# A change to a kernel

A Trainium2 kernel in raw Bass. Each change is traced through the code before it is run; then its result is given, and at the end why.

## The inputs

From the reference program:

~~~python
kernel_name = 'mk_lm_tower_d1_tok_ids1024_r4_413bc0'
~~~

The reference program's inputs, by name, type and shape:

~~~text
x: int32 [8, 512]
L0_tok_embed_table: float32 [500, 256]
L0_tok_conv_w: float32 [256, 1, 31]
L0_tok_conv_b: float32 [256]
L0_attn_w_qkv: float32 [256, 3072]
L0_attn_w_out: float32 [1024, 256]
L0_attn_b_out: float32 [256]
L0_ffn_router_w: float32 [8, 256]
L0_ffn_w1: float32 [256, 3072]
L0_ffn_w2: float32 [3072, 256]
~~~

## The kernel

This version passes the check below. Parts that the changes do not touch are left out, as marked.

~~~python
from contextlib import ExitStack
from dataclasses import dataclass
from typing import Callable
import concourse.bass as bass
from concourse import mybir
F32 = mybir.dt.float32
F32R = mybir.dt.float32r
BF16 = mybir.dt.bfloat16
I32 = mybir.dt.int32
U32 = mybir.dt.uint32
ALU = mybir.AluOpType
ACT = mybir.ActivationFunctionType
AX = mybir.AxisListType.X
P = 128
BATCHES, SEQ, DIM = 8, 512, 256
TOKENS = BATCHES * SEQ
TAPS = 31
PAD = TAPS // 2
HEADS, DH = 16, 64
INNER = HEADS * DH
SCALE = DH ** -0.5
EPS = 1e-5
BLK = 32
CG = P // BLK
NBLK = SEQ // BLK
GROUPS = DIM // CG
SETS = GROUPS // 4
WIN = 2 * BLK
PITCH = 64
KC = DIM // P
TT = SEQ // P
PAIRS = INNER // P
# ... lines 33 to 39 stand in the diff
WIDTHS = [NARROW_W] * 4 + [MAXW] * 4
NARROW = sum(w == NARROW_W for w in WIDTHS)
WIDE = EXPERTS - NARROW
FC = MAXW // P
TOPK = 2
QROWS = TOKENS + P
FILLER_ROW = EXPERTS * QROWS
ROW = DIM + 2
TILES = TOKENS * TOPK // P + EXPERTS - 1
AHEAD = 2
SLOTS = 8
TABLE = -(-TILES // SLOTS) * SLOTS
FILLERS = TABLE - TOKENS * TOPK // P
TURN = 2
RING = 4
TOTAL_W = sum(WIDTHS)
@dataclass
class Programs:
    sync: Callable
    gpsimd: Callable
    scalar: Callable
    vector: Callable
    tensor: Callable
    queued: object = None
    stored: object = None
class Batch:
    def __init__(self, n, par, half):
        self.n, self.par, self.half = n, par, half
    def nth(self, per, k):
        return self.n * per + k
    def is_first(self, count):
        return self.n < count
class Dispatch:
    def __init__(self, sbuf, sem):
        self.filler = sbuf("filler", [P, ROW])
        self.filler_at = sbuf("filler_at", [P, FILLERS, 2], I32)
        self.count = sbuf("count", [P, EXPERTS])
        self.count_i = sbuf("count_i", [P, EXPERTS], I32)
        self.tiles = sbuf("tiles", [P, EXPERTS])
        self.upto = sbuf("upto", [P, EXPERTS, EXPERTS])
# ... lines 80 to 85 left out
        self.consts, self.filler_ready, self.ends_ready, self.filled, self.chain, self.ready = (sem(n) for n in (
            "table_consts", "filler_ready", "ends_ready", "filled", "table_chain", "table_ready"))
def wait_apart(engine, sem, value, passed):
    engine.wait_ge(sem, value)
    engine.sem_inc(passed, 1)
def unless_none(fn):
    def part(b, *args):
        if b is not None:
            fn(b, *args)
    return part
def head_at(a, r):
    return 4 * (a // 2) + 2 * r + a % 2
def on_all(vector):
    return vector.partition_broadcast(P)
def tower(nc, x, embeddings, conv_w, conv_b, w_qkv, w_out, b_out, router_w, w1, w2, out):
    top = ExitStack()
    with top:
        bank = [top.enter_context(nc.psum_tensor(f"bank{i}", [P, 512], F32)) for i in range(8)]
        def sem(name):
            return top.enter_context(nc.semaphore(name))
        def sbuf(stack, name, shape, dt=F32):
            return stack.enter_context(nc.sbuf_tensor(name, shape, dt))
        taps_d = nc.dram_tensor("taps_d", [DIM + 1, PITCH], F32).ap()
        h_d = nc.dram_tensor("h_d", [TOKENS, DIM], F32).ap()
        queue_d = nc.dram_tensor("queue_d", [FILLER_ROW + FILLERS * P, ROW], F32).ap()
        ident = sbuf(top, "ident", [P, P])
        base = sbuf(top, "base", [P, EXPERTS])
        base0 = sbuf(top, "base0", [P, EXPERTS])
        store = sbuf(top, "store", [P, 3, TOTAL_W])
        table = Dispatch(lambda *args: sbuf(top, *args), sem)
        w1_first = sbuf(top, "w1_first", [P, 2, EXPERTS * MAXW], F32R)
        wqk_hi, wqk_lo = (w1_first[:, n].rearrange("p (k n) -> p k n", k=KC) for n in range(2))
        with ExitStack() as early:
            second_half = sbuf(early, "second_half", [P, 2 * EXPERTS * MAXW])[:]
        w1_second = sbuf(top, "w1_second", [P, 2, EXPERTS * MAXW], F32R)
        w1_parts = (w1_first, w1_second)
        w1_hi_ready, w1_lo_ready, w1_zero = (sem(n) for n in ("w1_hi_ready", "w1_lo_ready", "w1_zero"))
        h_stored = sem("h_stored")
        loaded = [sem(f"loaded{i}") for i in range(2)]
        raw_in = [sem(f"raw_in{n}") for n in range(4)]
        with ExitStack() as attn_ctx:
            wv_t = sbuf(attn_ctx, "wv_t", [P, PAIRS, DIM])
            wo = sbuf(attn_ctx, "wo", [P, PAIRS, DIM])
            bo_all = sbuf(attn_ctx, "bo_all", [P, DIM])
            h_in = sbuf(attn_ctx, "h_in", [P, 2, TT, DIM])
# ... lines 131 to 137 stand in the diff
                       w1_parts, w1_hi_ready, w1_lo_ready, w1_zero)
        with ExitStack() as ctx:
            expert_work = experts(nc, ctx, sem, bank, ident, store, raw_in, table, queue_d, out, w1_parts, w1_lo_ready,
                                  w1_zero, attending.queued, attending.stored)
            with nc.Block() as block:
                @block.sync
                def _(sp):
                    attending.sync(sp)
                    expert_work.sync(sp)
                @block.gpsimd
                def _(pool):
                    attending.gpsimd(pool)
                    expert_work.gpsimd(pool)
                @block.scalar
                def _(act):
                    attending.scalar(act)
                    expert_work.scalar(act)
                @block.vector
                def _(dve):
                    attending.vector(dve)
                    expert_work.vector(dve)
                @block.tensor
                def _(pe):
# ... lines 161 to 167 stand in the diff
    rows = second_half.rearrange("p (i c) -> p i c", c=DIM)
    turned = sbuf("turned", [P, 4, 4, NBLK + 1, BATCHES])
    taps = sbuf("taps", [P, KC, TAPS])
    padded = sbuf("padded", [P, KC, PITCH])
    zeros = sbuf("zeros", [1, PITCH])
    windows = sbuf("windows", [P, GROUPS, WIN])
    banded = sbuf("banded", [P, 2, 16, CG, WIN])
    same_ch = sbuf("same_ch", [P, CG])
    head_rows = sbuf("head_rows", [P, 1])
    tail_rows = sbuf("tail_rows", [P, 1])
    cb_all = sbuf("cb_all", [P, DIM])
    rw = sbuf("rw", [EXPERTS, DIM])
# ... lines 180 to 192 stand in the diff
    taps_out, gathered, zeros_ready = (sem(n) for n in ("taps_out", "gathered", "zeros_ready"))
    windows_in = [sem(f"windows_in{q}") for q in range(4)]
    padded_zero, padded_ready, ident_zero, ident_ready, masks_ready = (sem(n) for n in (
        "padded_zero", "padded_ready", "ident_zero", "ident_ready", "masks_ready"))
    rows_turned, turned_ready, banded_ready, conv_done, conv_added = (sem(n) for n in (
        "rows_turned", "turned_ready", "banded_ready", "conv_done", "conv_added"))
    wqk_hi_ready, wqk_lo_ready, wv_turned, wv_copied = (sem(n) for n in (
        "wqk_hi_ready", "wqk_lo_ready", "wv_turned", "wv_copied"))
    def load_windows(eng, q):
        width = 16 * PITCH
# ... lines 203 to 208 stand in the diff
            parts.append((src[:, INNER:].rearrange("p (j r x d) -> p r j x d", r=2, x=2, d=DH)[:, r],
                          dst[:, INNER:].rearrange("p (j x r d) -> p r j x d", r=2, x=2, d=DH)[:, r]))
        return parts
    with nc.Block() as block:
        @block.sync
        def _(sp):
            sp.dma_start(ids[:], x).then_inc(ids_in, 16)
            sp.dma_start(taps[:], conv_w.rearrange("(p a) o k -> p a (o k)", a=KC)).then_inc(taps_in, 16)
            sp.wait_ge(zeros_ready, 1)
            sp.dma_start(taps_d[DIM:DIM + 1, :], zeros[:]).then_inc(taps_out, 16)
            sp.wait_ge(padded_ready, 1)
            sp.dma_start(taps_d[0:DIM, :].rearrange("(p a) j -> p a j", a=KC), padded[:]).then_inc(taps_out, 16)
            sp.wait_ge(taps_out, 32)
            load_windows(sp, 0)
            load_windows(sp, 1)
            sp.dma_start(wv, w_qkv.rearrange("(k p) n -> p k n", p=P)[:, :, 2 * INNER:3 * INNER]
                         ).then_inc(wv_in, 16)
# ... lines 226 to 231 stand in the diff
                    sp.dma_start(wo[DH * r:DH * r + DH, c::2],
                                 w_out.rearrange("(j r c e) n -> r c e j n", r=2, c=2, e=DH)[r, c]
                                 ).then_inc(wo_in, 16)
            sp.dma_start(bo_all[:], on_all(b_out)).then_inc(wo_in, 16)
            sp.wait_ge(wo_in, 80)
            sp.wait_ge(conv_added, SETS)
            for b in range(2):
                sp.dma_start(h_in[:, b], stored_h(store, b).rearrange("s (i t c) -> s i t c", t=TT, c=DIM)
                             ).then_inc(loaded[b], 16)
        @block.gpsimd
        def _(pool):
            nc.gpsimd.memset(ident[:], 0.0).then_inc(ident_zero, 1)
            pool.wait_ge(ident_zero, 1)
            nc.gpsimd.affine_select(out=ident[:], in_=ident[:], compare_op=ALU.not_equal, fill=1.0, base=0,
                                    pattern=[[-1, P]], channel_multiplier=1).then_inc(ident_ready, 1)
            nc.gpsimd.iota(word_no[:], [[P, VC]], base=0, channel_multiplier=1,
                           allow_small_or_imprecise_dtypes=True).then_inc(word_no_ready, 1)
            pool.wait_ge(ids_in, 16)
            for i in range(GATHERED):
                pool.indirect_dma_start(out=rows[:, BLK - 1 - i, :], out_offset=None, in_=embeddings,
                                        in_offset=bass.IndirectOffsetOnAxis(ap=ids[:, i:i + 1].bitcast(U32), axis=0)
                                        ).then_inc(gathered, 16)
            for k in range(KC):
                pool.wait_ge(wqk_hi_ready, k + 1)
                for (src, high), (_, low) in zip(by_rows(wqk[:, k], wqk_hi[:, k]), by_rows(wqk[:, k], wqk_lo[:, k])):
                    last = nc.gpsimd.tensor_tensor(low, src, high.bitcast(F32), ALU.subtract)
# ... lines 258 to 282 stand in the diff
                    last = nc.scalar.activation(high, src, ACT.Copy)
                last.then_inc(wqk_hi_ready, 1)
            make_banded(2)
            make_banded(3)
        @block.vector
        def _(dve):
            nc.vector.memset(words[:, VC - 1], 0.0).then_inc(words_zero, 1)
            nc.vector.memset(padded[:], 0.0).then_inc(padded_zero, 1)
            nc.vector.memset(zeros[:], 0.0).then_inc(zeros_ready, 1)
            dve.wait_ge(padded_zero, 1)
            dve.wait_ge(taps_in, 16)
            nc.vector.tensor_copy(padded[:, :, PITCH - TAPS:PITCH], taps[:, :, ::-1]).then_inc(padded_ready, 1)
            dve.wait_ge(ident_ready, 1)
            nc.vector.tensor_reduce(same_ch[:], ident[:].rearrange("p (i c) -> p c i", c=CG), AX, ALU.add
                                    ).then_inc(masks_ready, 1)
            nc.vector.tensor_reduce(tail_rows[:], ident[:, P - CG * PAD:P], AX, ALU.add).then_inc(masks_ready, 1)
# ... lines 299 to 315 stand in the diff
                dst = turned[:, s % 4]
                nc.vector.tensor_copy(dst[:, :, 1:NBLK], src[:, :, 1:NBLK])
                nc.vector.tensor_scalar(dst[:, :, 0], src[:, :, 0], head_rows[:, 0:1], None, ALU.mult)
                nc.vector.tensor_scalar(dst[:, :, NBLK], src[:, :, 0], tail_rows[:, 0:1], None, ALU.mult
                                        ).then_inc(turned_ready, 1)
            def add_bias(s):
                dve.wait_ge(conv_done, s + 1)
                if s == 0:
                    dve.wait_ge(bias_in, 16)
                src = bank[4 + s % 4][:].rearrange("p (g c o) -> p g c o", g=4, c=CG)
                dst = h[:].rearrange("p o (c g) -> p g c o", c=CG)[:, 4 * s:4 * s + 4]
                bias = cb_all[:].rearrange("p (c g) -> p g c", c=CG)[:, 4 * s:4 * s + 4].unsqueeze(3
                    ).to_broadcast([P, 4, CG, BLK])
                nc.vector.tensor_tensor(dst, src, bias, ALU.add).then_inc(conv_added, 1)
            dve.wait_ge(ids_in, 16)
# ... lines 331 to 340 stand in the diff
                                      bank[n][:].rearrange("p (a k) -> p a k", a=2)).then_inc(wv_copied, 1)
# ... lines 342 to 348 stand in the diff
            for s in range(SETS):
                if s + 2 < SETS:
                    take_turned(s + 2)
                add_bias(s)
        @block.tensor
        def _(pe):
            def turn(s):
                if s >= 4:
                    pe.wait_ge(turned_ready, s - 3)
                else:
                    pe.wait_ge(wv_copied, s + 1)
                for g in range(4):
                    last = nc.tensor.transpose(bank[s % 4][:, P * g:P * g + P],
                                               rows.rearrange("p i (c g) -> p g (i c)", c=CG)[:, 4 * s + g],
                                               ident[:])
                last.then_inc(rows_turned, 1)
# ... lines 365 to 371 stand in the diff
                for g in range(4):
                    o = bank[4 + s % 4][:, P * g:P * g + P]
                    cols = turned[:, s % 4, g].rearrange("p s b -> p (s b)")
                    m = banded[:, (s // 4) % 2, 4 * (s % 4) + g]
                    nc.tensor.matmul(o, cols[:, 0:P], m[:, :, BLK:WIN], start=True, stop=False)
                    last = nc.tensor.matmul(o, cols[:, BATCHES:BATCHES + P], m[:, :, 0:BLK],
# ... lines 378 to 405 stand in the diff
                    for k in range(KC):
                        last = nc.tensor.transpose(bank[n][:, 256 * a + P * k:256 * a + P * k + P],
# ... lines 408 to 418 stand in the diff
            for s in range(SETS):
                if s + 2 < SETS:
                    turn(s + 2)
                conv(s)
def raw_piece(weights, n):
    w1, w2 = weights
    if n < KC:
        return w1.rearrange("(k p) n -> k p n", p=P)[n]
    return w2.rearrange("(h c p) n -> h p c n", p=P, h=2)[n - KC]
def raw_place(store, n):
    return store[:, n % 3] if n < KC else store[:, n % 3].rearrange("p (c n) -> p c n", n=DIM)
def stored_h(store, b):
    return store[b::BATCHES].rearrange("p a n -> p (a n)")[:, 0:BLK * DIM]
def store_h(sp, h_d, store, b):
    return sp.dma_start(h_d.rearrange("(b s o) c -> s b (o c)", b=BATCHES, o=BLK)[:, b], stored_h(store, b))
def piece(store, n, dst):
    r = store[:, n % 3]
    if n < KC:
        own = NARROW * NARROW_W
        return [(r[:, 0:own].rearrange("p (e w) -> p e w", w=NARROW_W),
                 dst[:, WIDE * MAXW:].rearrange("p (e w) -> p e w", w=MAXW)[:, :, 0:NARROW_W]),
                (r[:, own:], dst[:, 0:WIDE * MAXW])]
    r = r.rearrange("p (c n) -> p c n", n=DIM)
    if n == KC:
        return [(r[:, 0:8].rearrange("p (e c) n -> p e (c n)", c=2),
                 dst[:, WIDE * FC:].rearrange("p (e c) n -> p e (c n)", c=FC)[:, :, 0:2 * DIM]),
                (r[:, 8:12], dst[:, 0:4])]
    return [(r, dst[:, 4:WIDE * FC])]
def attend(nc, ctx, sem, bank, ident, base, base0, rw_t, w1, w2, h_d, store, h_in, loaded, h_stored, raw_in,
           table, queue_d, out, second_half, wqk_hi, wqk_lo, wv_t, wo, bo_all,
           w1_parts, w1_hi_ready, w1_lo_ready, w1_zero):
    def sbuf(name, shape, dt=F32):
        return ctx.enter_context(nc.sbuf_tensor(name, shape, dt))
    res = sbuf("res", [P, 2, TT, DIM])
    xn = sbuf("xn", [P, TT, DIM])
    xt_hi = sbuf("xt_hi", [P, 2, KC, SEQ], F32R)
    xt_lo = sbuf("xt_lo", [P, 2, KC, SEQ], F32R)
    q = second_half.rearrange("p (b t n) -> p b t n", b=2, t=TT)
    q_max = sbuf("q_max", [P, 2, 8])
    q_sum = sbuf("q_sum", [P, 2, 8])
# ... lines 459 to 491 left out
    before = sbuf("before", [P, P], BF16)
# ... lines 493 to 495 left out
    stored = [sem(f"stored{i}") for i in range(2)]
    consts_pool = sem("consts_pool")
    ln_chain, stats_ready, var_ready, rstd_ready, xn_ready = (
        sem(n) for n in ("ln_chain", "stats_ready", "var_ready", "rstd_ready", "xn_ready"))
    res_ready, qk_psum, xt_hi_ready, xt_lo_ready, q_chain = (
        sem(n) for n in ("res_ready", "qk_psum", "xt_hi_ready", "xt_lo_ready", "q_chain"))
    q_shifted, q_exp_ready, q_inv_ready, q_ready, k_max_ready = (
        sem(n) for n in ("q_shifted", "q_exp_ready", "q_inv_ready", "q_ready", "k_max_ready"))
    k_exp_ready, k_psum, k_ready, tail_chain, tail_psum = (
        sem(n) for n in ("k_exp_ready", "k_psum", "k_ready", "tail_chain", "tail_psum"))
    ctx_ready, g_ready, m_hi_ready, m_lo_ready, res_added = (
        sem(n) for n in ("ctx_ready", "g_ready", "m_hi_ready", "m_lo_ready", "res_added"))
    stats2_ready, var2_ready, rstd2_ready, row_ready, x2t_ready = (
        sem(n) for n in ("stats2_ready", "var2_ready", "rstd2_ready", "row_ready", "x2t_ready"))
    prob_exp_ready, counted_ready, rank_psum, slots_ready, queued = (
        sem(n) for n in ("prob_exp_ready", "counted_ready", "rank_psum", "slots_ready", "queued"))
    route_chain, logits_psum, logits_ready, dve_passed, pool_passed, pe_passed = (
        sem(n) for n in ("route_chain", "logits_psum", "logits_ready", "dve_passed", "pool_passed", "pe_passed"))
    QK_USES, Q_UNITS, TAIL_USES = 2 + 2 * TT + PAIRS, 2 * TT, 12
    LN_LINKS, Q_LINKS, TAIL_LINKS, BEST_LINKS, ROUTE_LINKS = 1, 2 * Q_UNITS, 2, 6, 15
    def qk_bank(use):
        return bank[use % 3]
    def k_bank(c):
        return bank[3 + c % 2]
    def tail_bank(use):
        return bank[5 + use % 3]
    def steps(engine, step):
        batches = [Batch(n, n % 2, n // 2) for n in range(BATCHES)]
        def at(n):
            return batches[n] if 0 <= n < BATCHES else None
        for n in range(-1, BATCHES + 2):
            step(at(n), at(n - 1), at(n + 1), at(n - 2))
    def sync(sp):
        @unless_none
        def load(b):
            if b.is_first(2):
                if b.n == 1:
                    for later in range(2, BATCHES):
                        store_h(sp, h_d, store, later).then_inc(h_stored, 16)
# ... lines 535 to 537 left out
            if b.is_first(3):
                sp.wait_ge(h_stored, 16 * (BATCHES - 2))
                for par in range(2):
                    sp.wait_ge(loaded[par], 16)
            sp.dma_start(h_in[:, b.par], h_d[b.n * SEQ:b.n * SEQ + SEQ, :].rearrange("(p t) c -> p t c", t=TT)
                         ).then_inc(loaded[b.par], 16)
            if b.is_first(3) and b.n == 2:
                for n in range(3):
                    sp.dma_start(raw_place(store, n), raw_piece((w1, w2), n)).then_inc(raw_in[n], 16)
                sp.wait_ge(table.filler_ready, 3)
                sp.dma_start(out[TOKENS:TOKENS + P, :], table.filler[:, 0:DIM]).then_inc(table.filled, 16)
                sp.dma_start(queue_d[FILLER_ROW:, :].rearrange("(k p) n -> p k n", p=P),
                             table.filler[:].unsqueeze(1).to_broadcast([P, FILLERS, ROW])).then_inc(table.filled, 16)
# ... lines 551 to 563 left out
        sp.dma_start(raw_place(store, 3), raw_piece((w1, w2), 3)).then_inc(raw_in[3], 16)
        sp.wait_ge(table.ends_ready, 1)
        for e in range(EXPERTS):
            at = sp.value_load(table.end_i[0:1, e:e + 1], min_val=0, max_val=FILLER_ROW)
            sp.dma_start(queue_d[bass.ds(at, P), :], table.filler[:]).then_inc(table.filled, 16)
    def gpsimd(pool):
# ... lines 570 to 583 left out
        nc.gpsimd.memset(table.upto[:], 1.0).then_inc(table.consts, 1)
# ... lines 585 to 587 left out
        nc.gpsimd.affine_select(out=table.upto[:], in_=table.upto[:], compare_op=ALU.is_ge, fill=0.0, base=0,
# ... lines 589 to 599 left out
        def residual(b):
            pool.wait_ge(loaded[b.par], (b.half + 1) * 16)
# ... lines 602 to 606 left out
            nc.gpsimd.tensor_tensor(res[:, b.par], h_in[:, b.par],
                                    bo_all[:].unsqueeze(1).to_broadcast([P, TT, DIM]), ALU.add
# ... lines 609 to 621 left out
        def q_norm(b, u):
            pool.wait_ge(q_inv_ready, b.nth(Q_UNITS, u + 1))
            v = q[:, b.par, u // 2, 512 * (u % 2):512 * (u % 2) + 512].rearrange("p (h d) -> p h d", d=DH)
            nc.gpsimd.tensor_tensor(v, v, q_inv[:, b.par, u].unsqueeze(2).to_broadcast([P, 8, DH]), ALU.mult
# ... lines 626 to 636 left out
        def w1_pads(last):
            pool.wait_ge(qk_psum, BATCHES * QK_USES)
            pool.wait_ge(tail_psum, last.nth(TAIL_USES, 2))
            for kk in range(KC):
                for part in range(2):
                    pad = w1_parts[kk][:, part].bitcast(F32)[:, WIDE * MAXW:]
# ... lines 643 to 660 left out
    def scalar(act):
        def copy(dst, src, waits, done):
            for s, v in waits:
                act.wait_ge(s, v)
            nc.scalar.activation(dst, src, ACT.Copy).then_inc(done, 1)
# ... lines 666 to 704 left out
        def w1_high(last, kk):
# ... lines 706 to 708 left out
            for src, dst in piece(store, kk, w1_parts[kk][:, 0]):
                done = nc.scalar.activation(dst, src, ACT.Copy)
# ... lines 711 to 751 left out
    def vector(dve):
# ... lines 753 to 760 left out
        def ln_stats(b):
            dve.wait_ge(loaded[b.par], (b.half + 1) * 16)
            for t in range(TT):
                last = nc.vector.bn_stats(stats[:, t], h_in[:, b.par, t])
# ... lines 765 to 769 left out
        def ln_apply(b):
# ... lines 771 to 773 left out
            for t in range(TT):
                last = nc.vector.tensor_scalar(xn[:, t], h_in[:, b.par, t], mean_var[:, t, 0:1], rstd[:, t:t + 1],
                                               ALU.subtract, ALU.mult)
            last.then_inc(xn_ready, 1)
        @unless_none
        def xt_low(b, kk):
            dve.wait_ge(xt_hi_ready, b.nth(KC, kk + 1))
            nc.vector.tensor_tensor(xt_lo[:, b.par, kk], qk_bank(kk)[:], xt_hi[:, b.par, kk].bitcast(F32),
                                    ALU.subtract).then_inc(xt_lo_ready, 1)
        @unless_none
        def q_shift(b, u):
# ... lines 785 to 789 left out
            nc.vector.tensor_tensor(v, src, q_max[:, u % 2].unsqueeze(2).to_broadcast([P, 8, DH]), ALU.subtract
# ... lines 791 to 806 left out
        def context_take(b, n):
# ... lines 808 to 811 left out
            nc.vector.tensor_tensor(context[:, 4 * n:4 * n + 4],
                                    tail_bank(n)[:, 0:4 * DH].rearrange("p (a d) -> p a d", a=4),
                                    k_inv[:, 4 * n:4 * n + 4].unsqueeze(2).to_broadcast([P, 4, DH]), ALU.mult
                                    ).then_inc(ctx_ready, 1)
        @unless_none
        def m_low(b):
            dve.wait_ge(m_hi_ready, b.nth(1, 1))
            nc.vector.tensor_tensor(m_lo[:], tail_bank(6)[:].rearrange("p (a n) -> p a n", a=2),
                                    m_hi[:].bitcast(F32), ALU.subtract).then_inc(m_lo_ready, 1)
# ... lines 821 to 838 left out
        def ln2_apply(b):
# ... lines 840 to 842 left out
            for t in range(TT):
                last = nc.vector.tensor_scalar(row[:, t, :, 0:DIM],
                                               res[:, b.par, t].unsqueeze(1).to_broadcast([P, TOPK, DIM]),
                                               mean_var2[:, t, 0:1], rstd2[:, t:t + 1], ALU.subtract, ALU.mult)
            last.then_inc(row_ready, 1)
        @unless_none
        def route_best(b):
# ... lines 850 to 863 left out
            full = [P, TOPK * TT, EXPERTS]
            then(nc.vector.tensor_tensor(
                which[:], expert_no[:].unsqueeze(1).to_broadcast(full),
                best_atf[:].rearrange("p c t -> p (c t)").unsqueeze(2).to_broadcast(full), ALU.is_equal))
# ... lines 868 to 871 left out
        def route_slots(b):
# ... lines 873 to 878 left out
            then(nc.vector.tensor_tensor(place[:], rank[:, 0:TT], base[:].unsqueeze(1).to_broadcast(
# ... lines 880 to 884 left out
            nc.vector.tensor_tensor(row[:, :, :, DIM], best[:, :, 0:TOPK],
                                    top_sum[:].unsqueeze(2).to_broadcast([P, TT, TOPK]), ALU.mult)
            then(nc.vector.tensor_copy(row[:].bitcast(I32)[:, :, :, DIM + 1],
                                       token_no[:].unsqueeze(2).to_broadcast([P, TT, TOPK])))
# ... lines 889 to 897 left out
        def w1_low(last, kk):
            dve.wait_ge(w1_hi_ready, kk + 1)
            hi, lo = (piece(store, kk, w1_parts[kk][:, part]) for part in range(2))
            for (src, high), (_, dst) in zip(hi, lo):
                done = nc.vector.tensor_tensor(dst, src, high.bitcast(F32), ALU.subtract)
# ... lines 903 to 950 left out
        space, at = x2_t[:].rearrange("p k n -> p (k n)"), [0]
        def taken(rows, n):
            at[0] += n
            return space[0:rows, at[0] - n:at[0]]
# ... lines 955 to 959 left out
        chained(nc.vector.tensor_tensor(table.count[:], base[:], base0[:], ALU.subtract))
# ... lines 961 to 967 left out
        chained(nc.vector.tensor_tensor(upto_tiles, table.upto[:], table.tiles[:].unsqueeze(1).to_broadcast(
            [P, EXPERTS, EXPERTS]), ALU.mult))
        chained(nc.vector.tensor_reduce(table.end[:], upto_tiles, AX, ALU.add))
        full = [1, TABLE, EXPERTS]
        chained(nc.vector.tensor_tensor(passed, table.end[0:1].unsqueeze(1).to_broadcast(full),
                                     table.tile_no[:].unsqueeze(2).to_broadcast(full), ALU.is_le))
        chained(nc.vector.tensor_reduce(expert_f, passed, AX, ALU.add))
        chained(nc.vector.tensor_tensor(passed, passed, table.tiles[0:1].unsqueeze(1).to_broadcast(full),
                                        ALU.mult))
        chained(nc.vector.tensor_reduce(start_f, passed, AX, ALU.add))
        chained(nc.vector.tensor_tensor(start_f, table.tile_no[:], start_f, ALU.subtract))
# ... lines 979 to 995 left out
    def tensor(pe):
        pe.wait_ge(consts_pool, 9)
        def first(b):
            return b.is_first(1)
        def qk_free(b, use):
            prev = use - 3
            if prev < 0:
                if first(b):
# ... lines 1004 to 1015 left out
        def tail_free(b, use):
            prev = use - 3
            if prev < 0 and first(b):
# ... lines 1019 to 1022 left out
        def xt(b, kk):
            pe.wait_ge(xn_ready, b.nth(1, 1))
            qk_free(b, kk)
            for t in range(TT):
                last = nc.tensor.transpose(qk_bank(kk)[:, P * t:P * t + P], xn[:, t, P * kk:P * kk + P], ident[:])
# ... lines 1028 to 1036 left out
        def q_unit(b, u):
# ... lines 1038 to 1042 left out
            split_product(qk_bank(2 + u)[:], [
                (xt_hi[:, b.par, kk, t:t + P], xt_lo[:, b.par, kk, t:t + P],
                 wqk_hi[:, kk, c:c + 512], wqk_lo[:, kk, c:c + 512]) for kk in range(KC)]
            ).then_inc(qk_psum, 1)
        @unless_none
        def k_unit(b, c):
            qk_free(b, 10 + c)
            w = slice(INNER + P * c, INNER + P * c + P)
            split_product(qk_bank(10 + c)[:], [
                (wqk_hi[:, kk, w], wqk_lo[:, kk, w], xt_hi[:, b.par, kk], xt_lo[:, b.par, kk])
                for kk in range(KC)]).then_inc(qk_psum, 1)
        @unless_none
        def k_turn(b, c):
            pe.wait_ge(k_exp_ready, b.nth(PAIRS, c + 1))
            if c >= 2 or not first(b):
                pe.wait_ge(k_ready, b.nth(PAIRS, c - 1))
            for t in range(TT):
                last = nc.tensor.transpose(k_bank(c)[:, P * t:P * t + P], k_exps[:, c % 2, P * t:P * t + P],
                                           ident[:])
# ... lines 1062 to 1077 left out
        def g_of(b, n):
# ... lines 1079 to 1082 left out
            for i in range(2):
                for x in range(2):
                    for r in range(2):
                        a = 4 * n + 2 * i + x
                        last = nc.tensor.matmul(
                            tail_bank(2 + 2 * n + r)[DH * x:DH * x + DH, DIM * i:DIM * i + DIM],
                            context[DH * r:DH * r + DH, a], wo[DH * r:DH * r + DH, a], start=True, stop=True,
# ... lines 1090 to 1092 left out
        def m_of(b):
            pe.wait_ge(g_ready, b.nth(4, 4))
            tail_free(b, 6)
            for kk in range(KC):
                for a in range(PAIRS):
                    last = nc.tensor.matmul(tail_bank(6)[:, DIM * kk:DIM * kk + DIM],
                                            wv_t[:, a, P * kk:P * kk + P], g[:, a],
# ... lines 1100 to 1114 left out
        def x2_turn(b):
            pe.wait_ge(row_ready, b.nth(1, 1))
            for kk in range(KC):
                tail_free(b, 9 + kk)
                for t in range(TT):
                    last = nc.tensor.transpose(tail_bank(9 + kk)[:, P * t:P * t + P],
                                               row[:, t, 0, P * kk:P * kk + P], ident[:])
                last.then_inc(tail_psum, 1)
        @unless_none
        def router(b):
            pe.wait_ge(x2t_ready, b.nth(KC, KC))
            tail_free(b, 11)
            for kk in range(KC):
                for t in range(TT):
                    last = nc.tensor.matmul(tail_bank(11)[COLS * t:COLS * t + COLS, 2 * P:3 * P], rw_t[:, kk],
# ... lines 1130 to 1133 left out
        def router_turn(b):
            pe.wait_ge(logits_ready, b.nth(1, 1))
            nc.tensor.transpose(tail_bank(11)[:, 0:P], logits_t, ident[:]).then_inc(tail_psum, 1)
        @unless_none
        def ranks(b):
            pe.wait_ge(counted_ready, b.nth(1, 1))
            for t in range(TT + 1):
                o = tail_bank(11)[:, P + EXPERTS * t:P + EXPERTS * t + EXPERTS]
                terms = [(every, s) for s in range(t)] + [(before, t)] * (t < TT)
                for n, (a, s) in enumerate(terms):
# ... lines 1144 to 1185 left out
def experts(nc, ctx, sem, bank, ident, store, raw_in, table, queue_d, out, w1_parts, w1_lo_ready, w1_zero, queued, stored):
    def sbuf(name, shape, dt=F32):
        return ctx.enter_context(nc.sbuf_tensor(name, shape, dt))
    w2_hi = sbuf("w2_hi", [P, EXPERTS * FC, DIM], F32R)
    w2_lo = sbuf("w2_lo", [P, EXPERTS * FC, DIM], F32R)
    rows = sbuf("queue_rows", [P, SLOTS, ROW])
# ... lines 1192 to 1199 left out
    rows_in = [sem(f"rows_in{i}") for i in range(SLOTS)]
    pads_zero = sem("pads_zero")
    w2_hi_ready, w2_lo_ready, x_turned, x_hi_ready, x_lo_ready, up_done, relu_ready, act_ready = (sem(n) for n in (
        "w2_hi_ready", "w2_lo_ready", "x_turned", "x_hi_ready", "x_lo_ready", "up_done", "relu_ready", "act_ready"))
    act_turned, a_hi_ready, a_lo_ready, down_done, y_ready, may_add = (sem(n) for n in (
        "act_turned", "a_hi_ready", "a_lo_ready", "down_done", "y_ready", "may_add"))
    row_used, sp_passed = (sem(n) for n in ("row_used", "sp_passed"))
    added = [sem(f"added{i}") for i in range(RING)]
# ... lines 1208 to 1215 left out
    def all_turns(engine, step):
        words = []
        for first in range(0, TILES + AHEAD, TURN):
            if first % SLOTS == 0 and first < TILES:
                words.append(engine.value_load(table.word_of[0:1, first // SLOTS:first // SLOTS + 1], min_val=0,
                                               max_val=EXPERTS ** SLOTS - 1))
            oldest = max(first - AHEAD, 0)
            with engine.If(((words[oldest // SLOTS] >> (3 * (oldest % SLOTS))) & (EXPERTS - 1)) < WIDE):
                for j in range(first, first + TURN):
                    step(words, j // SLOTS, j % SLOTS, MAXW)
            with engine.Else():
                for j in range(first, first + TURN):
                    step(words, j // SLOTS, j % SLOTS, NARROW_W)
    def sync(sp):
# ... lines 1230 to 1234 left out
        def load(j, at):
            if j >= SLOTS:
                sp.wait_ge(row_used, j - SLOTS + 1)
            sp.dma_start(rows[:, j % SLOTS], queue_d[bass.ds(at, P), :]).then_inc(rows_in[j % SLOTS], 16)
# ... lines 1239 to 1256 left out
    def gpsimd(pool):
# ... lines 1258 to 1268 left out
        for r, s in enumerate(added):
            pool.wait_ge(s, 16 * len(range(r, TILES, RING)))
    def scalar(act):
        def w2_high(n):
            act.wait_ge(raw_in[n], 16)
            for src, dst in piece(store, n, w2_hi):
                last = nc.scalar.activation(dst, src, ACT.Copy)
            last.then_inc(w2_hi_ready, 1)
        def x_high(j, u):
            need(act, x_turned, j + 1)
            need(act, up_done, j - 1)
            nc.scalar.activation(x_hi[:, u % 2], bank[u % 2][:, 0:DIM], ACT.Copy).then_inc(x_hi_ready, 1)
        def take_relu(j, u, width):
            need(act, up_done, j + 1)
            need(act, act_ready, j - 1)
            nc.scalar.activation(relu[:, u % 2, 0:width], bank[2 + u % 2][:, 0:width], ACT.Relu
                                 ).then_inc(relu_ready, 1)
        def act_high(j, u, width):
            need(act, act_turned, j + 1)
            need(act, down_done, j - 1)
            nc.scalar.activation(a_hi[:, u % 2, 0:width], bank[4 + u % 2][:, 0:width], ACT.Copy
                                 ).then_inc(a_hi_ready, 1)
        def take_y(turn, u):
            need(act, down_done, turn * SLOTS + u + 1)
            need(act, added[u % RING], adds_before(turn, u) * 16)
            nc.scalar.activation(y[:, u % RING], bank[6 + u % 2][:, 0:DIM], ACT.Copy).then_inc(y_ready, 1)
        def step(words, turn, u, width):
# ... lines 1296 to 1311 left out
    def vector(dve):
        def w2_low(n):
            dve.wait_ge(w2_hi_ready, n - 1)
            for (src, hi), (_, dst) in zip(piece(store, n, w2_hi), piece(store, n, w2_lo)):
                last = nc.vector.tensor_tensor(dst, src, hi.bitcast(F32), ALU.subtract)
            last.then_inc(w2_lo_ready, 1)
        def x_low(j, u):
            need(dve, x_hi_ready, j + 1)
            nc.vector.tensor_tensor(x_lo[:, u % 2], bank[u % 2][:, 0:DIM], x_hi[:, u % 2].bitcast(F32),
                                    ALU.subtract).then_inc(x_lo_ready, 1)
        def take_token(turn, u):
            need(dve, added[u % RING], adds_before(turn - 1, u + RING) * 16)
            nc.vector.tensor_copy(token_at[:, u:u + 1], rows[:, u, DIM + 1:ROW].bitcast(U32)
                                  ).then_inc(row_used, 1)
        def square(j, u, width):
            need(dve, relu_ready, j + 1)
            need(dve, act_turned, j - 1)
            nc.vector.scalar_tensor_tensor(out=act_w[:, u % 2, 0:width], in0=relu[:, u % 2, 0:width],
                                           scalar=rows[:, u, DIM:DIM + 1], in1=relu[:, u % 2, 0:width],
                                           op0=ALU.mult, op1=ALU.mult).then_inc(act_ready, 1)
        def act_low(j, u, width):
            need(dve, a_hi_ready, j + 1)
            nc.vector.tensor_tensor(a_lo[:, u % 2, 0:width], bank[4 + u % 2][:, 0:width],
                                    a_hi[:, u % 2, 0:width].bitcast(F32), ALU.subtract).then_inc(a_lo_ready, 1)
        def step(words, turn, u, width):
# ... lines 1337 to 1351 left out
    def tensor(pe):
        def x_turn(j, u, slot, turn):
            need(pe, rows_in[slot], (turn + 1) * 16)
            need(pe, x_lo_ready, j - 1)
            for k in range(KC):
                last = nc.tensor.transpose(bank[u % 2][:, P * k:P * k + P], rows[:, slot, P * k:P * k + P],
                                           ident[:])
# ... lines 1359 to 1366 left out
        def up(j, u, e, width):
# ... lines 1368 to 1370 left out
            split_product(bank[2 + u % 2][:, 0:width], [
# ... lines 1372 to 1374 left out
        def act_turn(j, u, width):
            need(pe, act_ready, j + 1)
            need(pe, a_lo_ready, j - 1)
            for f in range(width // P):
                last = nc.tensor.transpose(bank[4 + u % 2][:, P * f:P * f + P], act_w[:, u % 2, P * f:P * f + P],
                                           ident[:])
            last.then_inc(act_turned, 1)
        def down(j, u, e, width):
# ... lines 1383 to 1386 left out
            at = [bass.ds(e * (FC * DIM) + f * DIM, DIM) for f in range(chunks)]
            split_product(bank[6 + u % 2][:, 0:DIM], [
                (a_hi[:, u % 2, P * f:P * f + P], a_lo[:, u % 2, P * f:P * f + P], hi[:, at[f]], lo[:, at[f]])
                for f in range(chunks)], 3 * chunks).then_inc(down_done, 1)
        def expert_at(words, j):
            return (words[j // SLOTS] >> (3 * (j % SLOTS))) & (EXPERTS - 1)
        def step(words, turn, u, width):
            j = turn * SLOTS + u
            if j < TILES:
                up(j, u, expert_at(words, j), width)
# ... lines 1397 to 1403 left out
            if 2 <= j <= TILES + 1:
                down(j - 2, u, expert_at(words, j - 2), width)
# ... lines 1406 to 1414 left out
def kernel(**inputs):
# ... lines 1416 to 1420 left out
    for name in _INS:
# ... lines 1422 to 1426 left out
        args.append(nc.dram_tensor(f"in_{name}", a.shape, mybir.dt.from_np(a.dtype), kind="ExternalInput").ap())
# ... lines 1428 to 1431 left out
~~~

## The check

Each version is built for the chip and then run in the instruction-level simulator with its race detector on. The run must end, and the outputs must be finite and agree with the reference within bounds. A version can fail by a data race, a semaphore race, a deadlock, NaN or inf, wrong values, a read of memory that it has not written, or a refusal by the build. The simulator fills memory that was never written with NaN and refuses most reads of bytes that still belong to an earlier tile.

## Change 1, to the kernel above

~~~diff
--- before.py
+++ after.py
@@ -33,7 +33,8 @@
 COLS = P // TT
 VOCAB = 500
 VC = -(-VOCAB // P)
-PICKED = 10
+PICKED = 14
+HOTS = 12
 GATHERED = BLK - PICKED
 EXPERTS = 8
 NARROW_W, MAXW = 256, 512
@@ -131,7 +132,7 @@
             rw_t = sbuf(attn_ctx, "rw_t", [P, KC, COLS])
             with ExitStack() as conv_ctx:
                 convolve(nc, conv_ctx, sem, bank, ident, x, embeddings, conv_w, conv_b, w_qkv, w_out, b_out,
-                         taps_d, store, h_in, loaded, router_w, rw_t, second_half, wqk_hi, wqk_lo, wv_t, wo, bo_all)
+                         taps_d, store, h_in, loaded, router_w, rw_t, w1_first, second_half, wqk_hi, wqk_lo, wv_t, wo, bo_all)
             with ExitStack() as ctx:
                 attending = attend(nc, ctx, sem, bank, ident, base, base0, rw_t, w1, w2, h_d, store, h_in, loaded, h_stored, raw_in,
                        table, queue_d, out, second_half, wqk_hi, wqk_lo, wv_t, wo, bo_all,
@@ -161,7 +162,7 @@
                     attending.tensor(pe)
                     expert_work.tensor(pe)
 def convolve(nc, ctx, sem, bank, ident, x, embeddings, conv_w, conv_b, w_qkv, w_out, b_out,
-             taps_d, store, h_in, loaded, router_w, rw_t, second_half, wqk_hi, wqk_lo, wv_t, wo, bo_all):
+             taps_d, store, h_in, loaded, router_w, rw_t, w1_first, second_half, wqk_hi, wqk_lo, wv_t, wo, bo_all):
     def sbuf(name, shape, dt=F32):
         return ctx.enter_context(nc.sbuf_tensor(name, shape, dt))
     ids = sbuf("ids", [P, BLK], I32)
@@ -180,13 +181,17 @@
     h = store[:].rearrange("p a n -> p (a n)")[:, 0:BLK * DIM].rearrange("p (o c) -> p o c", c=DIM)
     wqk = sbuf("wqk", [P, KC, 2 * INNER])
     wv = h_in[:].rearrange("p b t c -> p (b t c)").rearrange("p (k n) -> p k n", k=KC)
-    spare = store[:].rearrange("p a n -> p (a n)")
-    words = spare[:, 0:VC * DIM].rearrange("p (k c) -> p k c", k=VC)
-    hot = spare[:, VC * DIM:VC * DIM + 2 * VC * P].rearrange("p (n k t) -> p n k t", n=2, k=VC)
+    words = store[:].rearrange("p a n -> p (a n)")[:, 0:VC * DIM].rearrange("p (k c) -> p k c", k=VC)
+    spare = w1_first[:].rearrange("p a n -> p (a n)")
+    words_hi, words_lo = (spare[:, n * VC * DIM:(n + 1) * VC * DIM].rearrange("p (k c) -> p k c", k=VC)
+                          for n in range(2))
+    hot = spare[:, 2 * VC * DIM:2 * VC * DIM + HOTS * VC * P].rearrange("p (n k t) -> p n k t", n=HOTS, k=VC)
+    touched = sbuf("touched", [1, PITCH])
     ids_f = sbuf("ids_f", [P, BLK])
     word_no = sbuf("word_no", [P, VC])
     words_zero, words_in, ids_ready, word_no_ready, ids_spread, hot_ready, picked_psum, picked = (sem(n) for n in (
         "words_zero", "words_in", "ids_ready", "word_no_ready", "ids_spread", "hot_ready", "picked_psum", "picked"))
+    words_hi_ready, words_lo_ready = (sem(n) for n in ("words_hi_ready", "words_lo_ready"))
     ids_in, taps_in, bias_in, wqk_in, wv_in, wo_in = (sem(n) for n in (
         "ids_in", "taps_in", "bias_in", "wqk_in", "wv_in", "wo_in"))
     rw_in, rw_turned, rw_copied = (sem(n) for n in ("rw_in", "rw_turned", "rw_copied"))
@@ -203,6 +208,8 @@
         src = bass.AP(taps_d.tensor, 16 * q * PITCH, [[1, BLK], [GROUPS * PITCH, CG], [1, width]])
         eng.dma_start(windows[:, 16 * q:16 * q + 16, :].rearrange("p g w -> p (g w)"), src
                       ).then_inc(windows_in[q], 16)
+    def spread_at(n):
+        return bank[4 + (n + 2) // 4][:, P * ((n + 2) % 4):P * ((n + 2) % 4) + P]
     def by_rows(src, dst):
         parts = [(src[:, 0:INNER], dst[:, 0:INNER])]
         for r in range(2):
@@ -226,6 +233,8 @@
             sp.dma_start(rw[:], router_w).then_inc(rw_in, 16)
             sp.dma_start(cb_all[:], on_all(conv_b)).then_inc(bias_in, 16)
             sp.wait_ge(gathered, 16 * GATHERED)
+            load_windows(sp, 2)
+            load_windows(sp, 3)
             sp.dma_start(wqk[:], w_qkv.rearrange("(k p) n -> p k n", p=P)[:, :, 0:2 * INNER]).then_inc(wqk_in, 16)
             for r in range(2):
                 for c in range(2):
@@ -258,25 +267,44 @@
                 last.then_inc(wqk_lo_ready, 1)
         @block.scalar
         def _(act):
-            act.wait_ge(words_zero, 1)
             whole = VOCAB // P
             act.dma_start(words[:, 0:whole], embeddings[0:whole * P].rearrange("(k p) c -> p k c", p=P)
                           ).then_inc(words_in, 16)
+            act.wait_ge(words_zero, 1)
             act.dma_start(words[0:VOCAB - whole * P, whole], embeddings[whole * P:VOCAB]).then_inc(words_in, 16)
-            act.wait_ge(taps_out, 32)
-            load_windows(act, 2)
-            load_windows(act, 3)
-            def make_banded(q):
-                act.wait_ge(windows_in[q], 16)
-                if q >= 2:
-                    act.wait_ge(conv_done, 4 * (q - 1))
-                for c in range(CG):
+            act.wait_ge(zeros_ready, 1)
+            nc.scalar.activation(touched[:], zeros[:], ACT.Copy)
+            def make_banded(q, first=0, upto=CG):
+                if first == 0:
+                    act.wait_ge(windows_in[q], 16)
+                    if q >= 2:
+                        act.wait_ge(conv_done, 4 * (q - 1))
+                for c in range(first, upto):
                     last = nc.scalar.activation(banded[:, q % 2, :, c, :], windows[:, 16 * q:16 * q + 16, :],
                                                 ACT.Copy, scale=same_ch[:, c:c + 1])
-                last.then_inc(banded_ready, 1)
+                if upto == CG:
+                    last.then_inc(banded_ready, 1)
+            def take_picked(pair):
+                act.wait_ge(picked_psum, pair + 1)
+                at = PICKED - 2 - 2 * pair
+                nc.scalar.activation(rows[:, at:at + 2, :], bank[pair][:].rearrange("p (n c) -> p n c", n=2),
+                                     ACT.Copy).then_inc(picked, 1)
+            act.wait_ge(words_in, 32)
+            for n in range(2):
+                nc.scalar.activation(words_hi[:, 2 * n:2 * n + 2], words[:, 2 * n:2 * n + 2], ACT.Copy
+                                     ).then_inc(words_hi_ready, 1)
+            take_picked(0)
+            take_picked(1)
             act.wait_ge(masks_ready, 3)
-            make_banded(0)
-            make_banded(1)
+            make_banded(0, 0, 2)
+            take_picked(2)
+            make_banded(0, 2)
+            take_picked(3)
+            make_banded(1, 0, 2)
+            take_picked(4)
+            make_banded(1, 2)
+            take_picked(5)
+            take_picked(6)
             act.wait_ge(wqk_in, 16)
             for k in range(KC):
                 for src, high in by_rows(wqk[:, k], wqk_hi[:, k]):
@@ -299,17 +327,18 @@
             nc.vector.tensor_reduce(head_rows[:], ident[:, 0:P - CG * PAD], AX, ALU.add).then_inc(masks_ready, 1)
             dve.wait_ge(masks_ready, 3)
             def take_hot(n):
-                dve.wait_ge(ids_spread, n + 1)
-                if n >= 2:
-                    dve.wait_ge(picked_psum, n - 1)
+                dve.wait_ge(ids_spread, (n + 2) // 4 + 1)
+                if n >= HOTS:
+                    dve.wait_ge(picked_psum, (n - HOTS) // 2 + 1)
                 full = [P, VC, P]
-                nc.vector.tensor_tensor(hot[:, n % 2], bank[5 + n % 2][:, 0:P].unsqueeze(1).to_broadcast(full),
+                nc.vector.tensor_tensor(hot[:, n % HOTS], spread_at(n).unsqueeze(1).to_broadcast(full),
                                         word_no[:].unsqueeze(2).to_broadcast(full), ALU.is_equal
                                         ).then_inc(hot_ready, 1)
-            def take_picked(n):
-                dve.wait_ge(picked_psum, n + 1)
-                nc.vector.tensor_copy(rows[:, PICKED - 1 - n, :], bank[7 if n % 2 else 4][:, 0:DIM]
-                                      ).then_inc(picked, 1)
+            def split_words(n):
+                dve.wait_ge(words_hi_ready, n + 1)
+                k = slice(2 * n, 2 * n + 2)
+                nc.vector.tensor_tensor(words_lo[:, k], words[:, k], words_hi[:, k].bitcast(F32), ALU.subtract
+                                        ).then_inc(words_lo_ready, 1)
             def take_turned(s):
                 dve.wait_ge(rows_turned, s + 1)
                 src = bank[s % 4][:].rearrange("p (g s b) -> p g s b", g=4, s=NBLK)
@@ -331,10 +360,10 @@
             nc.vector.tensor_copy(ids_f[:], ids[:]).then_inc(ids_ready, 1)
             dve.wait_ge(word_no_ready, 1)
             take_hot(0)
-            for n in range(PICKED):
-                if n + 1 < PICKED:
-                    take_hot(n + 1)
-                take_picked(n)
+            split_words(0)
+            split_words(1)
+            for n in range(1, PICKED):
+                take_hot(n)
             for n in range(4):
                 dve.wait_ge(wv_turned, n + 1)
                 nc.vector.tensor_copy(wv_t[:, 2 * n:2 * n + 2, :],
@@ -342,7 +371,7 @@
             dve.wait_ge(rw_turned, 1)
             nc.vector.memset(rw_t[:, :, EXPERTS:COLS], 0.0).then_inc(rw_copied, 1)
             nc.vector.tensor_copy(rw_t[:, :, 0:EXPERTS],
-                                  bank[4][:, 0:KC * EXPERTS].rearrange("p (k e) -> p k e", k=KC)
+                                  bank[7][:, 0:KC * EXPERTS].rearrange("p (k e) -> p k e", k=KC)
                                   ).then_inc(rw_copied, 1)
             take_turned(0)
             take_turned(1)
@@ -365,7 +394,7 @@
             def conv(s):
                 pe.wait_ge(turned_ready, s + 1)
                 pe.wait_ge(banded_ready, s // 4 + 1)
-                if s == 0:
+                if s == 3:
                     pe.wait_ge(rw_copied, 2)
                 if s >= 4:
                     pe.wait_ge(conv_added, s - 3)
@@ -378,28 +407,30 @@
                                             start=False, stop=True)
                 last.then_inc(conv_done, 1)
             def spread(n):
-                if n >= 2:
-                    pe.wait_ge(hot_ready, n - 1)
                 i = GATHERED + n
-                nc.tensor.matmul(bank[5 + n % 2][:, 0:P], ids_f[:, i:i + 1].to_broadcast([P, P]), ident[:],
-                                 start=True, stop=True).then_inc(ids_spread, 1)
+                last = nc.tensor.matmul(spread_at(n), ids_f[:, i:i + 1].to_broadcast([P, P]), ident[:],
+                                        start=True, stop=True)
+                if n % 4 == 1 or n == PICKED - 1:
+                    last.then_inc(ids_spread, 1)
             def pick(n):
                 pe.wait_ge(hot_ready, n + 1)
-                if n >= 2:
-                    pe.wait_ge(picked, n - 1)
-                for k in range(VC):
-                    last = nc.tensor.matmul(bank[7 if n % 2 else 4][:, 0:DIM], hot[:, n % 2, k], words[:, k],
-                                            start=(k == 0), stop=(k == VC - 1))
-                last.then_inc(picked_psum, 1)
+                upper = DIM * (1 - n % 2)
+                for part, words_part in enumerate((words_hi, words_lo)):
+                    if n == 0:
+                        pe.wait_ge(words_lo_ready if part else words_hi_ready, 2)
+                    for k in range(VC):
+                        last = nc.tensor.matmul(bank[n // 2][:, upper:upper + DIM], hot[:, n % HOTS, k],
+                                                words_part[:, k], start=(part == 0 and k == 0),
+                                                stop=(part == 1 and k == VC - 1))
+                if n % 2:
+                    last.then_inc(picked_psum, 1)
             pe.wait_ge(ident_ready, 1)
             pe.wait_ge(ids_ready, 1)
-            spread(0)
-            spread(1)
-            pe.wait_ge(words_in, 32)
+            for n in range(PICKED):
+                spread(n)
             for n in range(PICKED):
                 pick(n)
-                if n + 2 < PICKED:
-                    spread(n + 2)
+            pe.wait_ge(picked, 4)
             pe.wait_ge(wv_in, 16)
             for n in range(4):
                 for a in range(2):
@@ -408,11 +439,11 @@
                                                    wv[:, k, P * (2 * n + a):P * (2 * n + a) + P], ident[:])
                 last.then_inc(wv_turned, 1)
             pe.wait_ge(rw_in, 16)
-            pe.wait_ge(picked, PICKED)
             for k in range(KC):
-                last = nc.tensor.transpose(bank[4][:, EXPERTS * k:EXPERTS * k + EXPERTS], rw[:, P * k:P * k + P],
+                last = nc.tensor.transpose(bank[7][:, EXPERTS * k:EXPERTS * k + EXPERTS], rw[:, P * k:P * k + P],
                                            ident[0:EXPERTS, 0:EXPERTS])
             last.then_inc(rw_turned, 1)
+            pe.wait_ge(picked, PICKED // 2)
             pe.wait_ge(gathered, 16 * GATHERED)
             turn(0)
             turn(1)
~~~

### Trace

**1. Hunks in order.**
- `PICKED` 10→14, `HOTS` = 12, so `GATHERED` = 18.
- `w1_first` is passed into `convolve`.
- `words` stays in `store`. `words_hi`, `words_lo` and `hot` (12 slots) move into `w1_first` (F32R). New: `touched`, `words_hi_ready`, `words_lo_ready`.
- `spread_at(n)` packs four spreads into a bank, banks 4 to 7.
- SP loads windows 2 and 3 after `gathered`.
- ScalarE: the `words_zero` wait moves, a dummy Copy is added, `make_banded` is split, `take_picked(pair)` moves here, `words_hi` is written here.
- VectorE: new waits in `take_hot`, new `split_words`, the `rw_t` copy reads bank 7.
- TensorE: the `rw_copied` wait moves to `s == 3`; all spreads run first; `pick(n)` writes `bank[n // 2]`; waits `picked` ≥ 4 and ≥ 7; the `rw` transposes go to bank 7.

**2. Layout.** `w1_first` holds 2·8·512 = 8192 elements a partition. VC = 4. `words_hi` is [0, 1024), `words_lo` [1024, 2048), `hot` 12·512 = 6144 elements, [2048, 8192). It fits exactly. `wqk_hi` is [0, 4096) and `wqk_lo` [4096, 8192), so all three new names alias them. SBUF grows only by `touched`, 256 bytes.

**3. `words` loads.** The memset covers `words[:, 3]`. The first DMA writes chunks 0 to 2, disjoint from it; the second writes `words[0:116, 3]` behind `words_zero`. ScalarE reads behind `words_in` ≥ 32, the full count of both DMAs. Partitions 116 to 127 of chunk 3 are zero, and ScalarE waited on `words_zero` itself. `split_words(n)` inherits this through `words_hi_ready`. `touched` reads `zeros` behind `zeros_ready` and nothing reads it.

**4. Spreads.** n = 0, 1 → bank 4 columns 256, 384; n = 2..5 → bank 5; 6..9 → bank 6; 10..13 → bank 7. `ids_spread` rises at n = 1, 5, 9, 13 (13 % 4 = 1, a single increment), total 4. `take_hot(n)` waits for (n+2)//4 + 1: 1 for n = 0, 2 for n = 2..5, 4 for n = 13. Each wait covers its whole bank, so no read meets a spread into the same bank. The Trainium skill, "PSUM — Partial Sum Buffer", states that a first matmul clears written-bits and leaves data, and that matmuls complete in program order; four `start=True` spreads in a bank keep their values.

**5. Picks against spread banks.** Do picks overwrite spreads still being read? Pair p writes bank p, p = 0..6, with no `picked` wait.
- Bank 4: `pick(8)` waits `hot_ready` ≥ 9; its readers are `take_hot(0)`, `(1)`. Done.
- Bank 5: `pick(10)` waits ≥ 11; readers 2..5. Done.
- Bank 6: `pick(12)` waits ≥ 13; readers 6..9. Done.

Inside a bank, `pick(2p)` runs all eight matmuls into columns 256:512 before `pick(2p+1)` starts columns 0:256, so two groups are never open together. `take_picked(p)` reads only after the odd pick's increment.

**6. Slots of `hot`.** n = 12 reuses slot 0 and waits `picked_psum` ≥ 1, which follows picks 0 and 1. n = 13 reuses slot 1 and waits (13−12)//2 + 1 = 1. Both readers are complete, and those picks need only `hot_ready` ≥ 2, so no cycle forms.

**7. Row indices.** Token i belongs in row 31 − i; n gives i = 18 + n, row 13 − n. Pair 0: `at` = 12; columns 0:256 hold n = 1 → row 12, columns 256:512 hold n = 0 → row 13. Pair 6: `at` = 0; n = 13 → row 0, n = 12 → row 1. The gathers fill rows 31 to 14. All 32 rows are written, and `turn(0)` follows `picked` ≥ 7 and `gathered` ≥ 288.

**8. Aliasing with `wqk_hi`, `wqk_lo`.** ScalarE writes `wqk_hi` after `take_picked(6)`, whose wait `picked_psum` ≥ 7 follows every read of `words_hi`, `words_lo` and `hot` by TensorE. VectorE's read of `words_hi` precedes `words_lo_ready` ≥ 2, which `pick(0)` waits on; the `hot` writes precede `hot_ready` ≥ 14. ScalarE's own `words_hi` writes are behind the same chain. GpSimd writes `wqk_lo` behind `wqk_hi_ready` ≥ k+1 and so inherits `picked_psum` ≥ 7.

**9. Banks 0 to 3.** The `wv` transposes write `bank[n]` behind `picked` ≥ 4; one engine increments it in order, so pairs 0..3 have been read out.

**10. Bank 7.** The `rw` transposes lost their `picked` wait. The last reader is `take_hot(13)`, and `pick(13)` waited `hot_ready` ≥ 14 earlier on TensorE. VectorE copies behind `rw_turned`. `conv(3)` writes `bank[4 + 3]` and carries the `rw_copied` ≥ 2 wait. `conv(0..2)` write banks 4 to 6, last read by `take_picked(4..6)`, covered by `picked` ≥ 7.

**11. Cycles.** ScalarE: `words_hi` → `take_picked(0)` needs picks 0, 1, which need `hot_ready` and `words_lo_ready`; VectorE produces these behind `words_hi_ready` and `ids_spread`, both unblocked. `make_banded(0)`, `(1)` need windows 0, 1, issued by SP before `gathered`. `banded_ready` rises once a q, on the `upto == CG` call; the second call skips the `windows_in` wait already passed on that queue. Windows 2, 3 follow `taps_out` ≥ 32 on SP, and `make_banded(2)` waits on `windows_in[2]`. No wait is left unmet.

**12. `h` over `words`.** `add_bias` overwrites `store`; it follows `conv_done`, hence `picked` ≥ 7, hence the split reads.

**13. Values.** `hot` is 0 or 1, exact in any format; hi + lo rebuilds the embedding row, accumulated in one group from `start=(part == 0 and k == 0)`. Each id matches one (k, partition), and the zero rows add nothing.

**14. Operand legality.** The pick matmul has both operands F32R, 128×128 stationary, 256 output columns in one bank. `words_hi` is written by a ScalarE Copy and `words_lo` by a VectorE subtract, both as F32R, each element before its first read. New in kind is `is_equal` writing an F32R destination, with one PSUM input and one SBUF input, which meets the one-PSUM-input rule. Whether a compare may write float32r, the Trainium skill does not say; the dtype is four bytes at aligned offsets, and no printed line forbids it.

**15. Weighing.** No fault follows from the printed lines. The riskiest new access is the `wqk_hi` write over `words_hi` and `hot`, closed by `act.wait_ge(picked_psum, pair + 1)` at pair 6; next is the reuse of bank 7, closed by `hot_ready` ≥ 14 and `rw_copied` ≥ 2 at `s == 3`. The remaining doubt is the F32R compare output at build time. The forecast is a pass.

Verdict before the run: it passes the check (chance of passing: 85 in 100).

### Result

The version passed the check. It also gave the right result on a Trainium2 chip.

## Why change 1 passed

A near version failed with a data race:

~~~text
PsumBankConflict: PSUM bank conflict (core 0): DVE READ(bank4) and the earlier PE WRITE(bank4) both use PSUM bank 4, partitions 0-31, and nothing orders them: the earlier instruction is PE instruction #4 and engine DVE is only synchronized with PE instructions through #1.
Prior Instruction I-367 :  PE Matmult out=[dt.float32@bank4_set+384:[[512, 128], [1, 128]]] in=[dt.float32@ident_set:[[128, 128], [1, 128]], dt.float32@ids_f_set+21:[[32, 128], [0, 128]]] start_tensor_calc=True stop_tensor_calc=True tile_size=(128, 128) tile_position=(0, 0)  update:S[ids_spread]++1
[cut]
~~~

From that version to this one:

~~~diff
--- before.py
+++ after.py
@@ -210,5 +210,5 @@
                       ).then_inc(windows_in[q], 16)
     def spread_at(n):
-        return bank[4 + n // 4][:, P * (n % 4):P * (n % 4) + P]
+        return bank[4 + (n + 2) // 4][:, P * ((n + 2) % 4):P * ((n + 2) % 4) + P]
     def by_rows(src, dst):
         parts = [(src[:, 0:INNER], dst[:, 0:INNER])]
@@ -328,5 +328,5 @@
             dve.wait_ge(masks_ready, 3)
             def take_hot(n):
-                dve.wait_ge(ids_spread, n + 1)
+                dve.wait_ge(ids_spread, (n + 2) // 4 + 1)
                 if n >= HOTS:
                     dve.wait_ge(picked_psum, (n - HOTS) // 2 + 1)
@@ -409,6 +409,8 @@
             def spread(n):
                 i = GATHERED + n
-                nc.tensor.matmul(spread_at(n), ids_f[:, i:i + 1].to_broadcast([P, P]), ident[:],
-                                 start=True, stop=True).then_inc(ids_spread, 1)
+                last = nc.tensor.matmul(spread_at(n), ids_f[:, i:i + 1].to_broadcast([P, P]), ident[:],
+                                        start=True, stop=True)
+                if n % 4 == 1 or n == PICKED - 1:
+                    last.then_inc(ids_spread, 1)
             def pick(n):
                 pe.wait_ge(hot_ready, n + 1)
~~~

The likeliest break was packing several spread matmuls into one PSUM bank while VectorE reads that bank. The rule comes from the Trainium skill, "PSUM — Partial Sum Buffer": two engines on one bank and quadrant collide even at disjoint columns, so the guard goes by bank.

The near version guarded by address. `bank[4 + n // 4]` put spreads 0 to 3 in bank 4, each incremented `ids_spread`, and `take_hot(n)` waited for `n + 1`. The message's earlier instruction, I-367, writes `bank4_set+384` from `ids_f_set+21`: i = 18 + 3, column 128·3, which is `spread(3)`, PE instruction #4. VectorE was synchronized only through #1, so the reader is likely `take_hot(0)`, reading columns 0:128. By that page the two accesses raise a collision error on a chip if they overlap in time (not run).

This version increments only `if n % 4 == 1 or n == PICKED - 1`, at n = 1, 5, 9, 13, the last spread into banks 4, 5, 6, 7 under `spread_at`. `dve.wait_ge(ids_spread, (n + 2) // 4 + 1)` gives 1 for n = 0, 1 and 4 for n = 10 to 13, so each read follows every spread into its bank. Later picks into banks 4, 5, 6 first wait for `hot_ready` ≥ 9, 11, 13, past each bank's last VectorE reader.

The trace in hindsight. Step 4 decided it: "Each wait covers its whole bank", with increments recounted at n = 1, 5, 9, 13. Step 5 closed the reuse of banks 4 to 6. Step 6 is wrong in one clause: picks 0 and 1 do not need only `hot_ready` ≥ 2, since `pick(0)` also waits for `words_hi_ready` and `words_lo_ready` ≥ 2. Its conclusion holds, because both `split_words` calls precede `take_hot(12)` on VectorE, and step 11 traces those waits. Step 15 ranked the `wqk_hi` alias and bank 7 as riskiest and left out the reads of a bank still being filled with spreads, where the near version failed. The build and the chip result settle the doubt of steps 14 and 15: `is_equal` into an F32R destination was accepted and gave right values. Step 13 assumed that the F32R high and low parts rebuild the row; the result bears it out. No step rested on left-out lines.

To carry over. When several matmul outputs are packed into one PSUM bank and another engine reads any of them, check that the reader's wait is met only by the last matmul into that bank, or that every later matmul into it waits for the reader, since disjoint columns of one bank and quadrant still collide.
